# A change to a kernel

A Trainium2 kernel in Tile for eight cores. Each change is traced through the code before it is run; then its result is given, and at the end why.

## The inputs

From the reference program:

~~~python
kernel_name = 'mk_xattn_ffn_d1_seqx_r4_a789c2'
~~~

The reference program's inputs, by name, type and shape, before any split over the cores:

~~~text
x: bfloat16 [4, 512, 256]
ctx_1024: bfloat16 [4, 512, 256]
L0_xattn_Wq: bfloat16 [256, 256]
L0_xattn_bq: bfloat16 [256]
L0_xattn_Wo: bfloat16 [256, 256]
L0_xattn_bo: bfloat16 [256]
L0_ffn_gate_w: bfloat16 [8, 256]
L0_ffn_gate_b: bfloat16 [8]
L0_ffn_w1: bfloat16 [8, 256, 352]
L0_ffn_b1: bfloat16 [8, 352]
L0_ffn_w3: bfloat16 [8, 256, 352]
L0_ffn_b3: bfloat16 [8, 352]
L0_ffn_w2: bfloat16 [8, 352, 256]
L0_ffn_b2: bfloat16 [8, 256]
L0_ffn_sw1: bfloat16 [256, 352]
L0_ffn_sb1: bfloat16 [352]
L0_ffn_sw3: bfloat16 [256, 352]
L0_ffn_sb3: bfloat16 [352]
L0_ffn_sw2: bfloat16 [352, 256]
L0_ffn_sb2: bfloat16 [256]
~~~

## The kernel

This version passes the check below.

~~~python
import random
from concourse import mybir
import concourse.bass as bass
from concourse.masks import make_identity
BF = mybir.dt.bfloat16
F32 = mybir.dt.float32
U32 = mybir.dt.uint32
I32 = mybir.dt.int32
AF = mybir.ActivationFunctionType
OP = mybir.AluOpType
AX = mybir.AxisListType
ENG = mybir.EngineType
EPS = 1e-5
class Plan:
    def __init__(self, free, banks):
        self.free, self.banks, self.tasks = dict(free), [list(b) for b in banks], []
    def add(self, eng, dur, emit, deps=(), after=(), get=None, tags=None, put=None, weight=0.0, ready=0.0):
        t = dict(eng=eng, dur=dur, emit=emit, deps=list(deps), after=list(after), get=get, tags=tags, put=put,
                 weight=weight, ready=ready, start=None, n=len(self.tasks))
        self.tasks.append(t)
        return t
    @staticmethod
    def lat(a, b):
        if a["eng"] == b["eng"]:
            return {"PE": 0.0, "ACT": 0.14, "DVE": 0.12, "POOL": 0.1}[a["eng"]]
        return 0.2
    def est(self, t):
        if any(d["start"] is None for d in t["deps"] + t["after"]):
            return None
        at = max([self.free[t["eng"]], t["ready"]] + [d["start"] + d["dur"] + self.lat(d, t) for d in t["deps"]]
                 + [d["start"] + 0.001 for d in t["after"]])
        if t["get"]:
            free = [b[1] for b in self.banks if b[0] in t["tags"] and b[1] is not None]
            if not free:
                return None
            at = max(at, min(free) + 0.2)
        return at
    def run(self, noise=None, jitter=0.0):
        rank = {}
        for t in reversed(self.tasks):
            rank.setdefault(t["n"], t["dur"] + t["weight"])
            for d in t["deps"]:
                rank[d["n"]] = max(rank.get(d["n"], d["dur"] + d["weight"]), rank[t["n"]] + d["dur"] + self.lat(d, t))
        if noise:
            for n in sorted(rank):
                rank[n] += noise.uniform(-jitter, jitter)
        todo, held = list(self.tasks), {}
        while todo:
            ests = [(self.est(t), t) for t in todo]
            ests = [(a, t) for a, t in ests if a is not None]
            if not ests:
                return None
            first = min(ests, key=lambda x: x[0])
            eng = first[1]["eng"]
            at, t = max(((a, t) for a, t in ests if t["eng"] == eng and a <= first[0] + 0.1), key=lambda x: rank[x[1]["n"]])
            t["start"] = at
            if eng != "NONE":
                self.free[eng] = at + t["dur"]
            if t["get"]:
                b = min((b for b in self.banks if b[0] in t["tags"] and b[1] is not None), key=lambda b: b[1])
                b[1] = None
                held[t["get"]] = b
                t["tag"] = b[0]
            if t["put"]:
                held.pop(t["put"])[1] = at + t["dur"]
            todo.remove(t)
        return max(t["start"] + t["dur"] + t["weight"] for t in self.tasks)
    def order(self):
        return sorted(self.tasks, key=lambda t: (t["start"], t["n"]))
MID = [("PE", .13), ("DVE", .2), ("PE", .26), ("DVE", .34), ("DVE", .34), ("DVE", .08), ("ACT", .19), ("ACT", .09),
       ("DVE", .33), ("POOL", 1.19), ("POOL", .62), ("PE", .13), ("DVE", .2), ("PE", .13), ("DVE", .2), ("PE", .08), ("DVE", .08)]
ROUTE = [("DVE", .08), ("DVE", .13), ("DVE", .08), ("DVE", .08), ("DVE", .08), ("DVE", .07), ("DVE", .14), ("DVE", .14), ("DVE", .08), ("DVE", .07),
         ("PE", .07), ("DVE", .13)]
STEPS = [MID + [("ACT", .15)] + ROUTE,
         MID + [("DVE", .07), ("ACT", .15), ("DVE", .07), ("DVE", .12), ("DVE", .08), ("DVE", .08)] + ROUTE]
SILUS = ((0, 6), (6, 11), (11, 17), (17, 22), (22, 25))
ADDED = (0, 1, 2, 3, 8, 4, 5, 6, 7)
def expert_chunks(e):
    return (22, 23, 24) if e == 8 else tuple(range(352 * e // 128, (352 * e + 352 + 127) // 128))
def graph(units, started, joint, emit):
    plan = Plan(dict(PE=1.25, ACT=0.35, DVE=1.9, POOL=0.0, NONE=0.0),
                [("MB", 0.0), ("OB", 1.6), ("FB", 0.0), ("FB", 0.0)] + [("LB", 0.6)] * 4)
    def chain(j, begin, ready):
        done, last = {}, None
        for i in range(begin, len(STEPS[j])):
            eng, dur = STEPS[j][i]
            dep = [done[i - 1]] if i > begin else []
            if i == 11 and begin <= 8:
                dep = [done[8]]
            if i == 13 and begin <= 10:
                dep = [done[10], done[12]]
            bank = {}
            if eng == "PE":
                bank = dict(get=("mid", j, i), tags=("MB",))
            elif i > begin and STEPS[j][i - 1][0] == "PE" and i != 16:
                bank = dict(put=("mid", j, i - 1))
            elif i == 17 + j:
                bank = dict(put=("mid", j, 15))
            done[i] = last = plan.add(eng, dur, emit("mid", j), dep, [last] if last else [], ready=ready if i == begin else 0.0, **bank)
        return done
    c1 = chain(1, 0, 1.6)
    c0 = chain(0, 15, 1.0)
    xT = [[], [c1[12]]]
    prods = {}
    for i, (js, cs, how) in enumerate(units):
        n = len(js) * len(cs)
        key = ("u", i)
        dep = sum((xT[j] for j in js), [])
        act, dve = (.25 * n, .264 * n) if len(js) == 1 else (.35, .4)
        if how == "fold":
            dve = .07 + .135 * n
        if i < started:
            t = plan.add("NONE", 0.0, emit("none"), get=key, tags=("FB",))
        else:
            t = plan.add("PE", .133 * n, emit("mb", i), dep, get=key, tags=("LB", "FB"))
            t = plan.add("PE", (.2 if how == "fold" else .133) * n, emit("ma", i), [t])
        b = plan.add("ACT", act, emit("bias", i), [t])
        if how == "pool":
            b = plan.add("ACT", act, emit("bias1", i), [t], [b], put=key)
            b = plan.add("POOL", .28 * n, emit("pool", i), [b])
        else:
            b = plan.add("DVE", dve, emit("prod", i), [b], put=key)
        for j in js:
            for c in cs:
                prods[j, c] = b
    table = plan.add("ACT", 1.29, emit("none"), [c1[7]])
    c1[18]["deps"].append(table)
    hs = {}
    for i, (a, b) in enumerate(SILUS):
        for js in ([(0, 1)] if i in joint else [(0,), (1,)]):
            deps = [prods[j, c] for j in js for c in range(a, b) if (j, c) in prods]
            t = plan.add("ACT", .105 + .104 * (b - a) * len(js), emit("silu", js, a, b), [table] + deps)
            for j in js:
                for c in range(a, b):
                    hs[j, c] = t
    for j, ch in enumerate((c0, c1)):
        last, rw, rwT = None, ch[len(STEPS[j]) - 4], ch[len(STEPS[j]) - 1]
        for n, e in enumerate(ADDED):
            cs = expert_chunks(e)
            t = plan.add("PE", .133 * (len(cs) + (e == 8)), emit("out", j, e), {id(hs[j, c]): hs[j, c] for c in cs}.values(),
                         get=("o", j, e), tags=("OB", "MB", "FB", "LB"))
            if e == 8:
                t["deps"].append(rwT)
            last = plan.add("DVE", .34 if e == 8 else .4, emit("add", j, e, n == 0, n == 8),
                            [t, rw] + ([last] if last else []), put=("o", j, e), weight=0.0 if n < 8 else (7.5, 6.0)[j])
    return plan
NCH = 25
WARM = 5
UNITS = [
    ((0,), (2, 3), 'stt'),
    ((0,), (4, 5), 'fold'),
    ((0,), (6, 7), 'stt'),
    ((0,), (8, 9), 'stt'),
    ((0,), (10, 11), 'stt'),
    ((0,), (12, 13), 'stt'),
    ((0,), (14, 15), 'fold'),
    ((0,), (16, 17), 'stt'),
    ((0,), (18, 19), 'stt'),
    ((1,), (0, 1), 'pool'),
    ((1,), (2, 3), 'stt'),
    ((1,), (4, 5), 'stt'),
    ((1,), (6, 7), 'stt'),
    ((1,), (8, 9), 'stt'),
    ((1,), (10, 11), 'stt'),
    ((1,), (12, 13), 'pool'),
    ((1,), (14, 15), 'stt'),
    ((1,), (16, 17), 'stt'),
    ((1,), (18, 19), 'stt'),
    ((0, 1), (20,), 'pool'),
    ((0, 1), (21,), 'stt'),
    ((0, 1), (22,), 'stt'),
    ((0, 1), (23,), 'stt'),
    ((0, 1), (24,), 'pool'),
]
JOINT, SEED, JITTER = (), 339823, 0.5
GROUPS = [list(range(8))]
QLIM, KSCALE = 160.0, 0.4375
def input_shard_spec():
    return {
        "x": (("core_a", "core_b"), "hbm", None),
        "ctx_1024": (("core_a", "core_b"), None, None),
    }
def nosync(tc, a, b, why):
    tc.add_manual_dep(
        a.ins, b.ins.name,
        mybir.DependencyInfo(mybir.DependencyClass.NoSync, mybir.DependencyReason.DATA),
        reason=why,
    )
def kernel(tc, ins, outs):
    nc = tc.nc
    x, ctx = ins["x"], ins["ctx_1024"]
    Wq, bq, Wo, bo = (ins["L0_xattn_" + n] for n in ("Wq", "bq", "Wo", "bo"))
    P = {n: ins["L0_ffn_" + n] for n in ("gate_w", "gate_b", "w1", "b1", "w3", "b3", "w2", "b2", "sw1", "sb1", "sw3", "sb3", "sw2", "sb2")}
    out = outs[0]
    with (
        tc.sbuf_pool(name="cst", bufs=1) as cst,
        tc.sbuf_pool(name="wrk", bufs=2) as wrk,
        tc.psum_pool(name="ps", bufs=1) as ps,
    ):
        def T(shape, dt, name, pool=cst, **k):
            return pool.tile(shape, dt, name=name, **k)
        def SC(dt=F32):
            return scores.tile([128, 1024 if dt == F32 else 2048], dt, name="sc", tag="sc", bufs=2)
        def LB():
            return hidden.tile([128, 512], F32, name="lb", tag="lb", bufs=4)
        def FB(dt=F32):
            return ps.tile([128, 512 if dt == F32 else 1024], dt, name="fb", tag="fb", bufs=2)
        def MB(dt=F32):
            return ps.tile([128, 512 if dt == F32 else 1024], dt, name="mb", tag="mb", bufs=1)
        def OB(dt=F32):
            return ps.tile([128, 512 if dt == F32 else 1024], dt, name="ob", tag="ob", bufs=1)
        xs = T([128, 2, 256], BF, "xs")
        cx = T([128, 4, 256], BF, "cx")
        wq = T([128, 2, 256], BF, "wq")
        wo = T([128, 2, 256], BF, "wo")
        rq = T([2, 128], BF, "rq")
        rows = T([64, 128], BF, "rows")
        bob = T([128, 256], BF, "bob")
        gbb = T([128, 8], BF, "gbb")
        gw = T([8, 256], BF, "gw")
        b2a = T([128, 256], BF, "b2a")
        nc.scalar.dma_start(out=xs[:], in_=x[0].rearrange("(j p) d -> p j d", p=128))
        nc.sync.dma_start(out=cx[:], in_=ctx[0].rearrange("(j p) d -> p j d", p=128))
        nc.sync.dma_start(out=wq[:], in_=Wq[:, :].rearrange("(k p) d -> p k d", p=128))
        nc.sync.dma_start(out=rq[:], in_=bq[:].rearrange("(k p) -> k p", p=128))
        nc.scalar.preload_act_table_set("natural_log_exp_and_others")
        ident = T([128, 128], BF, "ident")
        make_identity(nc, ident[:])
        zero = T([128, 512], BF, "zero")
        nc.vector.memset(zero[:], 0.0)
        epst = T([128, 1], F32, "epst")
        nc.vector.memset(epst[:], EPS)
        mask = T([128, 8, 128], BF, "mask")
        nc.vector.memset(mask[:], 1.0)
        for hs in (0, 4):
            m = mask[:, hs:hs + 4, :]
            nc.gpsimd.affine_select(out=m, in_=m, compare_op=OP.is_ge, fill=0.0, base=-16 * hs,
                                    pattern=[[-16, 4], [0, 128]], channel_multiplier=1)
            nc.gpsimd.affine_select(out=m, in_=m, compare_op=OP.is_ge, fill=0.0, base=16 * hs + 15,
                                    pattern=[[16, 4], [0, 128]], channel_multiplier=-1)
        vaug = T([128, 4, 16, 17], BF, "vaug")
        nc.vector.memset(vaug[:, :, :, 16:17], 1.0)
        nc.vector.memset(rows[:], 0.0)
        nc.vector.memset(b2a[:], 0.0)
        ones = T([128, 128], BF, "ones")
        nc.vector.memset(ones[:], 1.0)
        ones16 = T([16, 128], BF, "ones16")
        nc.gpsimd.memset(ones16[:], 1.0)
        own = T([68, 4], BF, "own")
        nc.gpsimd.memset(own[:], 1.0)
        nc.gpsimd.affine_select(out=own[:], in_=own[:], compare_op=OP.is_ge, fill=0.0, base=0, pattern=[[-17, 4]], channel_multiplier=1)
        nc.gpsimd.affine_select(out=own[:], in_=own[:], compare_op=OP.is_ge, fill=0.0, base=16, pattern=[[17, 4]], channel_multiplier=-1)
        iota8 = T([128, 8], F32, "iota8")
        nc.gpsimd.iota(iota8[:], pattern=[[1, 8]], base=0, channel_multiplier=0, allow_small_or_imprecise_dtypes=True)
        w1 = T([128, 2, 3168], BF, "w1")
        w3 = T([128, 2, 3168], BF, "w3")
        w2 = T([128, NCH, 256], BF, "w2")
        nc.sync.dma_start(out=wo[:], in_=Wo[:, :].rearrange("(k p) d -> p k d", p=128))
        nc.sync.dma_start(out=bob[:], in_=bo[:].partition_broadcast(128))
        nc.sync.dma_start(out=gw[:], in_=P["gate_w"][:, :])
        for w, src in ((w1, "sw1"), (w3, "sw3")):
            nc.sync.dma_start(out=w[:, :, 2816:3168], in_=P[src][:, :].rearrange("(k p) h -> p k h", p=128))
        nc.sync.dma_start(out=rows[2:24, :], in_=P["b1"][:, :].flatten().rearrange("(c p) -> c p", p=128))
        nc.sync.dma_start(out=rows[24:26, :], in_=P["sb1"][0:256].rearrange("(c p) -> c p", p=128))
        nc.sync.dma_start(out=rows[26:27, 0:96], in_=P["sb1"][256:352].rearrange("(c p) -> c p", p=96))
        nc.sync.dma_start(out=rows[27:49, :], in_=P["b3"][:, :].flatten().rearrange("(c p) -> c p", p=128))
        nc.sync.dma_start(out=rows[49:51, :], in_=P["sb3"][0:256].rearrange("(c p) -> c p", p=128))
        nc.sync.dma_start(out=rows[51:52, 0:96], in_=P["sb3"][256:352].rearrange("(c p) -> c p", p=96))
        nc.sync.dma_start(out=gbb[:], in_=P["gate_b"][:].partition_broadcast(128))
        for e0 in (0, 2, 4, 6):
            for w, src in ((w1, "w1"), (w3, "w3")):
                for k in range(2):
                    nc.sync.dma_start(
                        out=w[:, k, e0 * 352:(e0 + 2) * 352].rearrange("p (e h) -> p e h", e=2),
                        in_=P[src][e0:e0 + 2, k * 128:(k + 1) * 128, :].rearrange("e p h -> p e h"),
                    )
        nc.sync.dma_start(out=w2[:, 22:24, :], in_=P["sw2"][0:256, :].rearrange("(c p) d -> p c d", p=128))
        nc.sync.dma_start(out=w2[0:96, 24, :], in_=P["sw2"][256:352, :])
        nc.sync.dma_start(out=b2a[0:8, :], in_=P["b2"][:, :])
        nc.sync.dma_start(out=b2a[8:9, :], in_=P["sb2"][:].unsqueeze(0))
        w2f = P["w2"][:, :, :].rearrange("e h d -> (e h) d")
        for a, b in ((0, 11), (11, 22)):
            nc.sync.dma_start(out=w2[:, a:b, :], in_=w2f[a * 128:b * 128, :].rearrange("(c p) d -> p c d", p=128))
        st = T([128, 2, 6], F32, "st")
        mv = T([128, 2, 2], F32, "mv")
        rstd = T([128, 2], F32, "rstd")
        xn = T([128, 2, 256], BF, "xn")
        xnT = [T([128, 2, 128], BF, f"xnT{j}") for j in range(2)]
        QT = [[T([128, 128], BF, f"QT{j}{c}") for c in range(2)] for j in range(2)]
        KT = [T([128, 512], BF, f"KT{c}") for c in range(2)]
        bqb = T([128, 2], BF, "bqb")
        bq32 = T([128, 2], F32, "bq32")
        Qb = [[[T([128, 4, 128], BF, f"Qb{j}{c}{h}") for h in range(2)] for c in range(2)] for j in range(2)]
        ctT = [T([128, 512], BF, f"ctT{k}") for k in range(2)]
        sqK = [T([128, 512], BF, f"sqK{c}") for c in range(2)]
        sqQ = [[T([128, 128], BF, f"sqQ{j}{c}") for c in range(2)] for j in range(2)]
        indK = T([128, 8], BF, "indK")
        gm = T([128, 1], F32, "gm")
        gf = T([128, 1], BF, "gf")
        gi = T([128, 1], I32, "gi")
        cB = T([128, 256], F32, "cB")
        xr = T([128, 2, 256], F32, "xr")
        U = T([128, NCH, 2, 128], BF, "U")
        H = T([128, NCH, 2, 128], BF, "H")
        rwp = [T([128, 128], BF, f"rwp{j}") for j in range(2)]
        x2 = [T([128, 256], F32, f"x2{j}") for j in range(2)]
        x2Tb = T([128, 2, 2, 128], BF, "x2T")
        x2T = [x2Tb[:, :, j, :] for j in range(2)]
        rw = [T([128, 8], F32, f"rw{j}") for j in range(2)]
        rwT = [T([128, 128], BF, f"rwT{j}") for j in range(2)]
        biasT = T([128, 64], F32, "biasT")
        gwT = T([128, 2, 8], BF, "gwT")
        for j in range(2):
            nc.gpsimd.memset(U[:, 24, j, :], 0.0)
            nc.gpsimd.memset(rwp[j][:], 0.0)
            nc.gpsimd.memset(rwp[j][:, 8:9], 1.0)
        def xstats(j):
            nc.vector.bn_stats(st[:, j, :], xs[:, j, :])
        def xaggr(j):
            nc.vector.bn_aggr(mv[:, j, :], st[:, j, :])
        def xrstd(j):
            nc.scalar.activation(rstd[:, j:j + 1], mv[:, j, 1:2], AF.Ln, bias=epst[:])
            nc.scalar.activation(rstd[:, j:j + 1], rstd[:, j:j + 1], AF.Exp, scale=-0.5)
        def xnorm(j):
            nc.vector.tensor_scalar(xn[:, j, :], xs[:, j, :], mv[:, j, 0:1], rstd[:, j:j + 1], OP.subtract, OP.mult)
        def xtrans(j, bank=MB):
            p = bank(BF)
            for k in range(2):
                nc.tensor.transpose(p[:, k * 128:(k + 1) * 128], xn[:, j, k * 128:(k + 1) * 128], ident[:])
            nc.vector.tensor_copy(xnT[j][:].rearrange("p k t -> p (k t)"), p[:, 0:256])
        def qproj(j, c, pool):
            q = pool()
            for k in range(2):
                nc.tensor.matmul(q[:, 0:128], wq[:, k, c * 128:(c + 1) * 128], xnT[j][:, k, :], start=k == 0, stop=k == 1)
            nc.vector.tensor_scalar(QT[j][c][:], q[:, 0:128], bq32[:, c:c + 1], None, OP.add)
        def qmask(j, c, h, eng):
            eng.tensor_tensor(Qb[j][c][h][:], QT[j][c][:].unsqueeze(1).to_broadcast([128, 4, 128]),
                              mask[:, 4 * h:4 * h + 4, :], OP.mult)
        def kproj(c):
            kp = FB()
            for k in range(2):
                nc.tensor.matmul(kp[:], wq[:, k, c * 128:(c + 1) * 128], ctT[k][:], start=k == 0, stop=k == 1)
            return kp
        def vproj(t2, eng):
            vp = FB()
            for t in (2 * t2, 2 * t2 + 1):
                for k in range(2):
                    nc.tensor.matmul(vp[:, (t % 2) * 256:(t % 2) * 256 + 256], ctT[k][:, t * 128:(t + 1) * 128], wq[:, k, :], start=k == 0, stop=k == 1)
            (eng.copy if eng is nc.scalar else eng.tensor_copy)(
                vaug[:, 2 * t2:2 * t2 + 2, :, 0:16], vp[:].rearrange("p (t h d) -> p t h d", t=2, d=16))
        def gwt(bank):
            rps = bank(BF)
            for k in range(2):
                nc.tensor.transpose(rps[:, 8 * k:8 + 8 * k], gw[:, k * 128:(k + 1) * 128], ident[0:8, 0:8])
            nc.vector.tensor_copy(gwT[:], rps[:, 0:16].rearrange("p (k e) -> p k e", k=2))
        def biast(bank):
            rps = bank(BF)
            nc.tensor.transpose(rps[:, 0:64], rows[:], ident[0:64, 0:64])
            nc.vector.tensor_copy(biasT[:], rps[:, 0:64])
        def residual(bank):
            cbp = bank()
            for c in range(2):
                nc.tensor.matmul(cbp[:, 0:256], bqb[:, c:c + 1].to_broadcast([128, 128]), wo[:, c, :], start=c == 0, stop=c == 1)
            nc.vector.tensor_tensor(cB[:], cbp[:, 0:256], bob[:], OP.add)
            for j in range(2):
                nc.gpsimd.tensor_tensor(xr[:, j, :], xs[:, j, :], cB[:], OP.add)
        def guard_squares():
            for c in range(2):
                nc.vector.tensor_tensor(sqK[c][:], KT[c][:], KT[c][:], OP.mult)
                for j in range(2):
                    nc.vector.tensor_tensor(sqQ[j][c][:], QT[j][c][:], QT[j][c][:], OP.mult)
        def guard_flag(bank):
            gp = bank()
            for c in range(2):
                for t in range(4):
                    i = c * 4 + t
                    nc.tensor.matmul(gp[:, i * 8:(i + 1) * 8], sqK[c][:, t * 128:(t + 1) * 128], indK[:], start=True, stop=True)
                for j in range(2):
                    i = 8 + c * 2 + j
                    nc.tensor.matmul(gp[:, i * 8:(i + 1) * 8], sqQ[j][c][:], mask[:, :, 0], start=True, stop=True)
            nc.vector.tensor_reduce(gm[:], gp[:, 0:96], AX.X, OP.max)
            nc.vector.tensor_scalar(gf[:], gm[:], QLIM, None, OP.is_gt)
        def guard_sum(bank):
            gp = bank()
            nc.tensor.matmul(gp[:, 0:1], ones[:], gf[:], start=True, stop=True)
            nc.vector.tensor_copy(gi[:], gp[:, 0:1])
        att = {}
        def S(k):
            j, s, p2 = k // 8, (k % 8) // 2, k % 2
            c, h = s // 2, s % 2
            sc = SC()
            for i in range(2):
                t = 2 * p2 + i
                nc.tensor.matmul(sc[:, i * 512:(i + 1) * 512], KT[c][:, t * 128:(t + 1) * 128],
                                 Qb[j][c][h][:].rearrange("p h q -> p (h q)"), start=True, stop=True)
            att[k] = sc
        def E(k):
            j, s, p2 = k // 8, (k % 8) // 2, k % 2
            if p2 == 0:
                att["pt", j, s] = T([128, 4, 512], BF, "pt", wrk, bufs=3)
            pt = att["pt", j, s]
            nc.scalar.activation(pt[:, 2 * p2:2 * p2 + 2, :], att.pop(k)[:].rearrange("p (t n) -> p t n", t=2), AF.Exp, scale=0.25)
        def PV(k):
            j, s = k // 8, (k % 8) // 2
            if s == 0:
                att["o", j] = OB()
            ov = att["o", j][:, 0:272].rearrange("p (h d) -> p h d", d=17)
            pt = att.pop(("pt", j, s))
            for h in range(4):
                for t in range(4):
                    nc.tensor.matmul(ov[:, 4 * s + h, :], pt[:, t, h * 128:(h + 1) * 128], vaug[:, t, 4 * s + h, :],
                                     start=t == 0, stop=t == 3)
        def normalise(at, o):
            ov = o[:, 0:272].rearrange("p (h d) -> p h d", d=17)
            rs = T([128, 16], F32, "rs", wrk)
            nc.vector.reciprocal(rs[:], ov[:, :, 16])
            nc.vector.tensor_tensor(at[:].rearrange("p (h d) -> p h d", d=16), ov[:, :, 0:16],
                                    rs[:].unsqueeze(2).to_broadcast([128, 16, 16]), OP.mult)
        def finish_attention(j, bank):
            at = att["at", j] = T([128, 256], BF, "at", wrk)
            normalise(at, att["o", j])
            with tc.If(unsafe > 0, preferred_fallthrough_block=False):
                mx = T([128, 16], F32, "mx", wrk)
                mb = T([128, 16], BF, "mb", wrk)
                mT = T([16, 128], BF, "mT", wrk)
                mm = T([16, 16, 128], BF, "mm", wrk)
                for h in range(16):
                    s = bank()
                    nc.tensor.matmul(s[:, 0:512], Qb[j][h // 8][h // 4 % 2][:, h % 4, :], KT[h // 8][:], start=True, stop=True)
                    nc.vector.tensor_reduce(mx[:, h:h + 1], s[:, 0:512], AX.X, OP.max)
                nc.vector.tensor_scalar(mb[:], mx[:], -1.0, None, OP.mult)
                tp = MB(BF)
                nc.tensor.transpose(tp[0:16, 0:128], mb[:], ident[:])
                nc.vector.tensor_copy(mT[:], tp[0:16, 0:128])
                nc.vector.tensor_tensor(mm[:], mT[:].unsqueeze(1).to_broadcast([16, 16, 128]),
                                        ident[0:16, 0:16].unsqueeze(2).to_broadcast([16, 16, 128]), OP.mult)
                o = OB()
                for s in range(4):
                    pm = T([128, 4, 512], BF, "pm", wrk, bufs=1)
                    wm = T([68, 4, 128], BF, "wm", wrk, bufs=1)
                    for t in range(4):
                        sc = bank()
                        nc.tensor.matmul(sc[:, 0:512], KT[s // 2][:, t * 128:(t + 1) * 128],
                                         Qb[j][s // 2][s % 2][:].rearrange("p h q -> p (h q)"), start=True, stop=False)
                        nc.tensor.matmul(sc[:, 0:512], ones16[:], mm[:, 4 * s:4 * s + 4, :].rearrange("p h q -> p (h q)"),
                                         start=False, stop=True)
                        nc.scalar.activation(pm[:, t, :], sc[:, 0:512], AF.Exp, scale=0.25)
                    w = MB()
                    for t in range(4):
                        nc.tensor.matmul(w[0:68, :], vaug[:, t, 4 * s:4 * s + 4, :].rearrange("p h d -> p (h d)"), pm[:, t, :],
                                         start=t == 0, stop=t == 3)
                    nc.vector.tensor_tensor(wm[:], w[0:68, :].rearrange("p (h q) -> p h q", h=4),
                                            own[:].unsqueeze(2).to_broadcast([68, 4, 128]), OP.mult)
                    for h in range(4):
                        nc.tensor.matmul(o[:, 68 * s:68 * s + 68], wm[:, h, :], ident[0:68, 0:68], start=h == 0, stop=h == 3)
                normalise(at, o)
        def mid(j):
            def turn(dst, src):
                tp = MB(BF)
                for k in range(2):
                    nc.tensor.transpose(tp[:, k * 128:(k + 1) * 128], src[:, k * 128:(k + 1) * 128], ident[:])
                yield
                nc.vector.tensor_copy(dst, tp[:, 0:256].rearrange("p (k t) -> p k t", k=2))
            at = att["at", j]
            aT = T([128, 2, 128], BF, "aT", wrk)
            yield from turn(aT[:], at)
            yield "aT"
            op = MB()
            for k in range(2):
                nc.tensor.matmul(op[:, 0:256], aT[:, k, :], wo[:, k, :], start=k == 0, stop=k == 1)
            yield
            nc.vector.tensor_tensor(x2[j][:], op[:, 0:256], xr[:, j, :], OP.add)
            s2 = T([128, 6], F32, "s2", wrk)
            m2 = T([128, 2], F32, "m2", wrk)
            r2 = T([128, 1], F32, "r2", wrk)
            yield
            nc.vector.bn_stats(s2[:], x2[j][:])
            yield
            nc.vector.bn_aggr(m2[:], s2[:])
            yield "x2"
            nc.scalar.activation(r2[:], m2[:, 1:2], AF.Ln, bias=epst[:])
            yield
            att["exp"] = nc.scalar.activation(r2[:], r2[:], AF.Exp, scale=-0.5)
            yield "r2"
            x2n = T([128, 256], BF, "x2n", wrk)
            nc.vector.tensor_scalar(x2n[:], x2[j][:], m2[:, 0:1], r2[:], OP.subtract, OP.mult)
            yield
            xf = T([128, 256], F32, "xf", wrk)
            xl = T([128, 256], BF, "xl", wrk)
            xlT = T([128, 2, 128], BF, "xlT", wrk)
            nc.gpsimd.tensor_scalar(xf[:], x2[j][:], m2[:, 0:1], r2[:], OP.subtract, OP.mult)
            yield
            nc.gpsimd.tensor_tensor(xl[:], xf[:], x2n[:], OP.subtract)
            yield "x2n"
            yield from turn(x2T[j], x2n)
            yield "x2T"
            yield from turn(xlT[:], xl)
            yield "xlT"
            lg = MB()
            for n, (v, k) in enumerate([(v, k) for v in (x2T[j], xlT) for k in range(2)]):
                nc.tensor.matmul(lg[:, 0:8], v[:, k, :], gwT[:, k, :], start=n == 0, stop=n == 3)
            nm = T([128, 1], F32, "nm", wrk)
            ex = T([128, 8], F32, "ex", wrk)
            se = T([128, 1], F32, "se", wrk)
            sm = T([128, 8], F32, "sm", wrk)
            bi = T([128, 8], F32, "bi", wrk)
            t8 = T([128, 8], F32, "t8", wrk)
            i8 = T([128, 8], U32, "i8", wrk)
            f2 = T([128, 2], F32, "f2", wrk)
            r0 = T([128, 8], F32, "r0", wrk)
            yield
            nc.vector.tensor_reduce(nm[:], lg[:, 0:8], AX.X, OP.max, negate=True)
            yield "logits"
            if j == 0:
                nc.scalar.activation(ex[:], lg[:, 0:8], AF.Exp, bias=nm[:], accum_out=se[:])
                yield "ex"
            else:
                th = T([128, 8], F32, "th", wrk)
                nh = T([128, 1], F32, "nh", wrk)
                nc.vector.tensor_scalar(nh[:], nm[:], 0.5, None, OP.mult)
                yield
                a = nc.scalar.activation(th[:], lg[:, 0:8], AF.Tanh, bias=nh[:], scale=0.5)
                nosync(tc, a, att["exp"], "tanh table after the exps")
                yield "ex"
                nc.vector.tensor_scalar(ex[:], th[:], -1.0, 1.0, OP.mult, OP.add)
                yield
                nc.vector.reciprocal(ex[:], ex[:])
                yield
                nc.vector.scalar_tensor_tensor(ex[:], th[:], 1.0, ex[:], OP.add, OP.mult)
                yield
                nc.vector.tensor_reduce(se[:], ex[:], AX.X, OP.add)
                yield
            nc.vector.reciprocal(se[:], se[:])
            yield
            nc.vector.tensor_scalar(sm[:], ex[:], se[:], None, OP.mult)
            yield
            nc.vector.tensor_tensor(bi[:], sm[:], gbb[:], OP.add)
            yield
            nc.vector.max(t8[:], bi[:])
            yield
            nc.vector.max_index(i8[:], t8[:], bi[:])
            yield
            nc.vector.tensor_copy(f2[:], i8[:, 0:2])
            yield
            nc.vector.scalar_tensor_tensor(r0[:], iota8[:], f2[:, 0:1], sm[:], OP.is_equal, OP.mult)
            yield
            nc.vector.scalar_tensor_tensor(rw[j][:], iota8[:], f2[:, 1:2], sm[:], OP.is_equal, OP.mult)
            yield
            nc.vector.tensor_tensor(rw[j][:], rw[j][:], r0[:], OP.add)
            yield
            nc.vector.tensor_copy(rwp[j][:, 0:8], rw[j][:])
            yield
            tp = MB(BF)
            nc.tensor.transpose(tp[:, 0:128], rwp[j][:], ident[:])
            yield
            nc.vector.tensor_copy(rwT[j][:], tp[:, 0:128])
            att["rw"] = 1
            yield "rw"
        class Unit:
            def __init__(self, js, cs, how):
                self.js, self.cs, self.fold = js, cs, how == "fold"
                self.m = 96 if cs == (24,) else 128
                self.out = U[:, cs[0], :, :] if len(js) == 2 else U[:, cs[0]:cs[-1] + 1, js[0], :]
                self.n = len(js) * len(cs)
                self.parts = [(cs[0], 0, 256)] if len(js) == 2 else [(c, i * 128, i * 128 + 128) for i, c in enumerate(cs)]
            def mb(self, bank):
                self.f = bank()
                self.half(self.f[:, 0:256], w3)
            def ma(self):
                self.half(self.f[:, 256:512], w1, self.fold)
            def half(self, f, wt, pre=False):
                n, c0, m = len(self.cs), self.cs[0], self.m
                if pre:
                    nc.tensor.matmul(f[:, 0:n * 128], rows[:], ident[0:64, 2 + c0:2 + c0 + n].unsqueeze(2).to_broadcast([64, n, 128]),
                                     start=True, stop=False)
                for i, (c, lo, hi) in enumerate(self.parts):
                    for k in range(2):
                        x = x2Tb[:, k, :, :].rearrange("p j t -> p (j t)") if len(self.js) == 2 else x2T[self.js[0]][:, k, :]
                        nc.tensor.matmul(f[0:m, lo:hi], wt[:, k, c * 128:c * 128 + m], x, start=k == 0 and not pre,
                                         stop=k == 1 and (not pre or i == n - 1))
            def bias(self, eng="act"):
                self.tb = T([128, 256], BF, "tb", wrk, bufs=12)
                for c, lo, hi in self.parts:
                    b, b3c = self.f[0:self.m, lo:hi], biasT[0:self.m, 27 + c:28 + c]
                    if eng == "act":
                        nc.scalar.activation(self.tb[0:self.m, lo:hi], b, AF.Identity, bias=b3c)
                    else:
                        nc.vector.tensor_scalar(self.tb[0:self.m, lo:hi], b, b3c, None, OP.add)
            def bias1(self):
                self.ta = T([128, 256], BF, "ta", wrk, bufs=4)
                for c, lo, hi in self.parts:
                    nc.scalar.activation(self.ta[0:self.m, lo:hi], self.f[0:self.m, 256 + lo:256 + hi], AF.Identity,
                                         bias=biasT[0:self.m, 2 + c:3 + c])
            def pool(self):
                v = lambda t: t[0:self.m, 0:self.n * 128].rearrange("p (c t) -> p c t", t=128)
                nc.gpsimd.tensor_tensor(self.out[0:self.m], v(self.ta), v(self.tb), OP.mult)
            def prod(self):
                m = self.m
                if self.fold:
                    nc.vector.tensor_tensor(self.out[0:m], self.f[0:m, 256:256 + self.n * 128].rearrange("p (c t) -> p c t", t=128),
                                            self.tb[0:m, 0:self.n * 128].rearrange("p (c t) -> p c t", t=128), OP.mult)
                    return
                for c, lo, hi in self.parts:
                    o = U[0:m, c, :, :].rearrange("p j t -> p (j t)") if len(self.js) == 2 else U[0:m, c, self.js[0], :]
                    nc.vector.scalar_tensor_tensor(o, self.f[0:m, 256 + lo:256 + hi], biasT[0:m, 2 + c:3 + c],
                                                   self.tb[0:m, lo:hi], OP.add, OP.mult)
        def silu(js, c0, c1):
            j0, j1 = js[0], js[-1] + 1
            a = nc.scalar.activation(H[:, c0:c1, j0:j1, :], U[:, c0:c1, j0:j1, :], AF.Silu)
            nosync(tc, a, att["exp"], "silu table after the exps")
        cuts = {352 * e // 128: (352 * e % 128, i) for i, e in enumerate((1, 2, 3, 5, 6, 7))}
        w2lo = T([128, 6, 256], BF, "w2lo")
        w2hi = T([128, 6, 256], BF, "w2hi")
        def split_w2():
            for c, (r, i) in cuts.items():
                nc.gpsimd.affine_select(out=w2lo[:, i, :], in_=w2[:, c, :], compare_op=OP.is_ge, fill=0.0,
                                        base=r - 1, pattern=[[0, 256]], channel_multiplier=-1)
                nc.gpsimd.affine_select(out=w2hi[:, i, :], in_=w2[:, c, :], compare_op=OP.is_ge, fill=0.0,
                                        base=-r, pattern=[[0, 256]], channel_multiplier=1)
        fin = [T([128, 256], BF, f"fin{j}") for j in range(2)]
        acc = [T([128, 256], F32, f"acc{j}") for j in range(2)]
        class Out:
            def __init__(self, j):
                self.j, self.o = j, {}
            def mm(self, e, bank):
                j, o = self.j, bank()
                self.o[e], lo = o, 352 * e
                if e == 8:
                    for c in (22, 23, 24):
                        m = 96 if c == 24 else 128
                        nc.tensor.matmul(o[:, 0:256], H[0:m, c, j, :], w2[0:m, c, :], start=c == 22, stop=False)
                    nc.tensor.matmul(o[:, 0:256], rwT[j][:], b2a[:], start=False, stop=True)
                    return
                cs = expert_chunks(e)
                for n, c in enumerate(cs):
                    w = w2[:, c, :]
                    if c in cuts:
                        w = (w2hi if c * 128 < lo else w2lo)[:, cuts[c][1], :]
                    nc.tensor.matmul(o[:, 0:256], H[:, c, j, :], w, start=n == 0, stop=n == len(cs) - 1)
            def add(self, e, first, last):
                j, o = self.j, self.o.pop(e)[:, 0:256]
                src, dst = x2[j] if first else acc[j], fin[j] if last else acc[j]
                if e == 8:
                    nc.vector.tensor_tensor(dst[:], o, src[:], OP.add)
                else:
                    nc.vector.scalar_tensor_tensor(dst[:], o, rw[j][:, e:e + 1], src[:], OP.mult, OP.add)
        every = [T([128, 8, 256], BF, f"every{j}") for j in range(2)]
        def send(j, fin):
            with tc.collective(replica_groups=GROUPS, shared_outs=[every[j][:]], sems=1) as cc:
                (recv,) = cc.sems
                cc.remote_dma_broadcast_einops(every[j][:], fin[:], remote_sem=recv, repeat="R p f -> S p R f")
                cc.wait_inc(recv, 16, acquire=[every[j][:]])
            nc.sync.dma_start(out=out[:].flatten_outer_dims().rearrange("(r j p) d -> p j r d", j=2, p=128)[:, j], in_=every[j][:])
        def run(g, n=1000):
            for _ in range(n):
                if next(g, "end") == "end":
                    return
        def until(g, mark):
            for m in g:
                if m == mark:
                    return
        ordered = tc.manual_schedule(engines={ENG.PE, ENG.Activation, ENG.DVE, ENG.Pool})
        ordered.__enter__()
        scores_pool = tc.psum_pool(name="scores", bufs=1)
        scores = scores_pool.__enter__()
        junk = SC()
        for i in range(WARM):
            nc.tensor.matmul(junk[:, 0:512], zero[:, 0:128], zero[:], start=True, stop=True)
        xstats(0)
        xaggr(0)
        ctp = [OB(BF), FB(BF)]
        for k in range(2):
            for t in range(4):
                nc.tensor.transpose(ctp[k][:, t * 128:(t + 1) * 128], cx[:, t, k * 128:(k + 1) * 128], ident[:])
        nc.scalar.copy(ctT[0][:], ctp[0][:, 0:512])
        nc.vector.tensor_copy(ctT[1][:], ctp[1][:, 0:512])
        xrstd(0)
        xstats(1)
        kp0 = kproj(0)
        xnorm(0)
        xtrans(0)
        nc.scalar.copy(KT[0][:], kp0[:])
        bp = OB(BF)
        nc.tensor.transpose(bp[:, 0:2], rq[:], ident[0:2, 0:2])
        xaggr(1)
        xrstd(1)
        nc.vector.tensor_copy(bq32[:], bp[:, 0:2])
        nc.vector.tensor_copy(bqb[:], bp[:, 0:2])
        qproj(0, 0, MB)
        qmask(0, 0, 0, nc.vector)
        kp1 = kproj(1)
        nc.scalar.copy(KT[1][:], kp1[:])
        vproj(0, nc.scalar)
        S(0)
        S(1)
        xnorm(1)
        qmask(0, 0, 1, nc.vector)
        E(0)
        E(1)
        vproj(1, nc.vector)
        qproj(0, 1, MB)
        xtrans(1, OB)
        qmask(0, 1, 0, nc.vector)
        S(2)
        E(2)
        S(3)
        E(3)
        qproj(1, 0, MB)
        qmask(1, 0, 0, nc.vector)
        qmask(1, 0, 1, nc.gpsimd)
        PV(1)
        S(4)
        E(4)
        qmask(0, 1, 1, nc.vector)
        qproj(1, 1, FB)
        qmask(1, 1, 0, nc.gpsimd)
        qmask(1, 1, 1, nc.gpsimd)
        S(5)
        E(5)
        nc.vector.tensor_scalar(indK[:], mask[:, :, 0], KSCALE, None, OP.mult)
        guard_squares()
        PV(3)
        residual(FB)
        S(6)
        E(6)
        guard_flag(MB)
        S(7)
        E(7)
        guard_sum(FB)
        PV(5)
        gwt(FB)
        S(8)
        E(8)
        biast(MB)
        unsafe = nc.values_load(gi[0:1, 0:1], engines=[ENG.PE, ENG.DVE, ENG.Activation], min_val=0, max_val=128)
        PV(7)
        S(9)
        E(9)
        finish_attention(0, FB)
        m0 = mid(0)
        until(m0, "aT")
        S(10)
        E(10)
        until(m0, "x2")
        S(11)
        E(11)
        PV(9)
        S(12)
        until(m0, "r2")
        E(12)
        until(m0, "x2n")
        S(13)
        E(13)
        until(m0, "x2T")
        S(14)
        E(14)
        A = [Unit((0,), (0, 1), "stt")] + [Unit(*u) for u in UNITS]
        A[0].mb(FB)
        A[0].ma()
        A[0].bias("dve")
        S(15)
        E(15)
        A[0].prod()
        PV(11)
        A[1].mb(FB)
        A[1].ma()
        PV(13)
        split_w2()
        until(m0, "xlT")
        PV(15)
        finish_attention(1, SC)
        m1 = mid(1)
        scores_pool.__exit__(None, None, None)
        hidden_pool = tc.psum_pool(name="hidden", bufs=1)
        hidden = hidden_pool.__enter__()
        bank = dict(MB=MB, OB=OB, FB=FB, LB=LB)
        gens, outs2 = [m0, m1], [Out(0), Out(1)]
        issue = dict(
            none=lambda tag: None,
            mid=lambda tag, j: next(gens[j], None),
            mb=lambda tag, i: A[i + 1].mb(bank[tag]),
            ma=lambda tag, i: A[i + 1].ma(),
            bias=lambda tag, i: A[i + 1].bias(),
            bias1=lambda tag, i: A[i + 1].bias1(),
            pool=lambda tag, i: A[i + 1].pool(),
            prod=lambda tag, i: A[i + 1].prod(),
            silu=lambda tag, js, a, b: silu(js, a, b),
            out=lambda tag, j, e: outs2[j].mm(e, bank[tag]),
            add=lambda tag, j, e, first, last: outs2[j].add(e, first, last),
        )
        plan = graph(UNITS, 1, JOINT, lambda kind, *args: (kind, args))
        plan.run(random.Random(SEED), JITTER)
        for t in plan.order():
            kind, args = t["emit"]
            issue[kind](t.get("tag"), *args)
        ordered.__exit__(None, None, None)
        hidden_pool.__exit__(None, None, None)
        send(0, fin[0])
        send(1, fin[1])
~~~

## The check

Each version is built for the chip and then run in the instruction-level simulator with its race detector on. The run must end, and the outputs must be finite and agree with the reference within bounds. A version can fail by a data race, a semaphore race, a deadlock, NaN or inf, wrong values, a read of memory that it has not written, or a refusal by the build. The simulator fills memory that was never written with NaN and refuses most reads of bytes that still belong to an earlier tile. Tile gives a tile its slot at its first write; tiles of one tag take their slots in the order in which the code first writes them, while other ready work may be reordered; a deadlock over slots is found when the kernel is built.

## Change 1, to the kernel above

~~~diff
--- before.py
+++ after.py
@@ -1,6 +1,8 @@
 import random
 from concourse import mybir
 import concourse.bass as bass
+from concourse.kernels.custom_comms.operand import get_peer_info
+from concourse.libnrt import ArmIdentity
 from concourse.masks import make_identity
 BF = mybir.dt.bfloat16
 F32 = mybir.dt.float32
@@ -180,6 +182,7 @@
         "x": (("core_a", "core_b"), "hbm", None),
         "ctx_1024": (("core_a", "core_b"), None, None),
     }
+CORES = [[ArmIdentity(n * 128 + k, n=256) for k in range(128)] for n in range(2)]
 def nosync(tc, a, b, why):
     tc.add_manual_dep(
         a.ins, b.ins.name,
@@ -645,11 +648,19 @@
                 else:
                     nc.vector.scalar_tensor_tensor(dst[:], o, rw[j][:, e:e + 1], src[:], OP.mult, OP.add)
         every = [T([128, 8, 256], BF, f"every{j}") for j in range(2)]
-        def send(j, fin):
-            with tc.collective(replica_groups=GROUPS, shared_outs=[every[j][:]], sems=1) as cc:
-                (recv,) = cc.sems
-                cc.remote_dma_broadcast_einops(every[j][:], fin[:], remote_sem=recv, repeat="R p f -> S p R f")
-                cc.wait_inc(recv, 16, acquire=[every[j][:]])
+        def send(cc):
+            for arm in tc.SwitchCoreId([ENG.Pool], n=256):
+                rank = arm.logical % 8
+                chip = {a.logical % 8: a.pa for a in CORES[arm.node_id_4] if a.logical // 8 == arm.logical // 8}
+                to = get_peer_info(arm.pa, chip[0])
+                for j in range(2):
+                    cc.remote_dma(every[j][:, rank, :], fin[j][:], remote_sem=cc.sems[j], pid=to.peer_pid,
+                                  routing_id=to.peer_routing_id, dma_engine_mask=to.peer_dma_mask)
+                if rank == 0:
+                    for j in range(2):
+                        cc.wait_inc(cc.sems[j], sum(bin(get_peer_info(pa, chip[0]).peer_dma_mask).count("1") for pa in chip.values()),
+                                    acquire=[every[j][:]])
+        def store(j):
             nc.sync.dma_start(out=out[:].flatten_outer_dims().rearrange("(r j p) d -> p j r d", j=2, p=128)[:, j], in_=every[j][:])
         def run(g, n=1000):
             for _ in range(n):
@@ -795,5 +806,7 @@
             issue[kind](t.get("tag"), *args)
         ordered.__exit__(None, None, None)
         hidden_pool.__exit__(None, None, None)
-        send(0, fin[0])
-        send(1, fin[1])
+        with tc.collective(replica_groups=GROUPS, shared_outs=[e[:] for e in every], sems=2) as cc:
+            send(cc)
+        store(0)
+        store(1)
~~~

### Trace

1. The diff, hunk by hunk.
 - Imports: `get_peer_info` and `ArmIdentity` are added. No memory is touched.
 - `CORES`: two lists of 128 identities, built in Python from `n * 128 + k` with `n=256`.
 - `send`: `send(j, fin)`, with one collective and one semaphore per `j`, becomes `send(cc)` with `SwitchCoreId([ENG.Pool], n=256)`. It touches `fin[0..1]`, `every[0..1][:, rank, :]` and `cc.sems[0..1]`.
 - `store(j)`: the output DMA leaves `send` and keeps its access patterns.
 - Tail: one collective with `shared_outs` of both `every` tiles and `sems=2`, then `store(0)` and `store(1)`.

2. Imports and `CORES`. The list runs over 0..127 and 128..255. `chip = {a.logical % 8: a.pa for a in CORES[arm.node_id_4] if a.logical // 8 == arm.logical // 8}` keeps the identities of one group of eight. For logical 0 the keys are 0..7 from logical 0..7. For logical 77 the group is 72..79 and the rank is 5. For 255 the group is 248..255 and the rank is 7. Does `CORES[arm.node_id_4]` index past 2? For 256 identities the list has two halves, and the index is in range if the attribute is `logical // 128`. Its definition is left out, so no fault can be charged to it. The chip has eight NeuronCores, by the overview in the Trainium skill, so eight keys per group agree with `GROUPS = [list(range(8))]`.

3. Shapes of the new DMA. `every[j]` is `T([128, 8, 256], BF, ...)`, so `every[j][:, rank, :]` is [128, 256] in bf16, 512 bytes per partition at offset `rank * 512`. `fin[j]` is `T([128, 256], BF, ...)`, also 512 bytes. Rank 0 fills bytes 0..511, rank 3 fills 1536..2047, rank 7 fills 3584..4095. The eight blocks cover all 4096 bytes and none overlap. Source and destination dtypes match, both lie in SBUF, and dim 0 carries the partitions. No new tile is created, so no space sum is due.

4. Are the sources complete? `fin[j]` is written by `add` with `last` true, that is `n == 8`, expert 7 in `ADDED`. That is one DVE write over all 256 columns for each `j`. The remote DMA reads `fin[j][:]` on the Pool arm. Both the write and the read name the tile, and Tile derives the read-after-write wait from tile accesses. This closes on `src, dst = x2[j] if first else acc[j], fin[j] if last else acc[j]`.

5. The destination core. In the old code `cc.remote_dma_broadcast_einops(every[j][:], fin[:], remote_sem=recv, repeat="R p f -> S p R f")` delivered each of the eight blocks to each core `S`. In the new code the peer is always the same: `to = get_peer_info(arm.pa, chip[0])`. By hand:
 - rank 0: sends `fin[0]` and `fin[1]` to chip[0], block 0.
 - rank 1: sends to chip[0], block 1.
 - rank 4: sends to chip[0], block 4.
 - rank 7: sends to chip[0], block 7.
 There is no loop over the other seven peers. The transfer is a gather into rank 0, no longer an all-gather.

6. Semaphores on rank 0. The wait is for `sum(bin(get_peer_info(pa, chip[0]).peer_dma_mask).count("1") for pa in chip.values())`, one term for each of eight senders, each the number of set bits of the mask that the same sender passes as `dma_engine_mask=to.peer_dma_mask`. Sender and waiter form the same call with the same two addresses, so the count equals one increment per engine in the mask. The old constant was 16 for eight senders, which would be two per sender; if each mask has two bits, the new sum is also 16. The mask's contents are left out, but both sides are computed from it.

7. Could one `j` satisfy the wait of the other? Each `j` uses its own semaphore, `remote_sem=cc.sems[j]` and `cc.wait_inc(cc.sems[j], ...)`, with `sems=2`. The DMA page of the Trainium skill warns that two transfers in flight on one semaphore can let a partial count pass. Here eight senders share a semaphore, but the wait is for their full total, so no subset meets it. Each sender sends once per semaphore. The semaphore question closes for rank 0.

8. Is rank 0 able to hang on its own wait? Its two sends are issued before the `if rank == 0:` waits on the same Pool stream, and the other seven cores send without waiting for data. No circular wait follows from the printed lines.

9. Ranks 1..7. The guard `if rank == 0:` leaves those arms with two sends and no `wait_inc`. Their own `cc.sems` receive nothing, so an absent wait leaves no unmatched increments. What do their `every[0]` and `every[1]` hold? Writers of `every`, searched by name: the allocation `every = [T([128, 8, 256], BF, f"every{j}") ...]` writes nothing; there is no memset; the only writer is the remote DMA of step 5, whose target is chip[0]. On rank 1 the local address of `every[j][:, 1, :]` only names the destination offset; the bytes land in rank 0's SBUF. So on seven cores all 4096 bytes per partition of both tiles are unwritten.

10. Who reads them? The tail runs `store(0)` and `store(1)` outside the switch, with no rank condition. Each is `nc.sync.dma_start(out=out[:]..., in_=every[j][:])`. On rank 0 it reads eight delivered blocks after the acquire. On ranks 1..7 the same DMA copies the whole of `every[j]`, 128 x 8 x 256 elements, to `out`. The simulator fills memory that was never written with NaN, so the full output of seven cores becomes NaN.

11. Could `out` of ranks 1..7 be irrelevant? No function that names output placement is printed; only `input_shard_spec` is. In the passing version each core stores the whole output after an all-gather, with no rank condition, which suits an output held complete by every core. If only core 0's output were compared and a NaN copy elsewhere were tolerated, the change would be sound. The printed lines do not establish that, and the check asks for finite outputs and faults a read of unwritten memory.

12. Could the unwritten read be refused earlier as another tile's bytes? `every` sits in the `cst` pool with `bufs=1` and a unique name per `j`, so no earlier tile of its tag held the slot. `shared_outs=[e[:] for e in every]` declares them as outputs of the collective, which gives Tile a writer. A plain DMA copy then carries the NaN on, and the first sign is NaN in an output more than a refused read.

13. Order on rank 0 between the arrivals and the store: `acquire=[every[j][:]]` ties the tile to the wait, and the SP store names the same tile after the collective closes. No race is seen there. On the other ranks nothing writes, so there is nothing to race with.

14. Weighing. Rank 0's gather, offsets and counts hold. The fault met on every schedule is that seven of eight cores store `every`, which only rank 0 receives; their outputs should be NaN. The neighbouring label is a read of unwritten memory; NaN in the output is the likelier report. The remaining doubt is whether any core but 0 is compared.

Verdict before the run: it produces NaN or inf (chance of passing: 27 in 100).

### Result

The version read memory that it had not written, or went out of bounds.

~~~text
concourse.bass_interp.WorkerFailure: Worker process crashed during simulation: 2 (exit code 1), 6 (exit code 1)
Worker 2 raised RuntimeError: Attempt to read data for sbuf tensor every0_245 (id: 83) accessed memory that's uninitialized
(The other workers' errors are in this exception's `raised`, and on stderr.)
~~~

## Why change 1 failed

Another version passed the same check. Against the failing version:

~~~diff
--- before.py
+++ after.py
@@ -317,6 +317,9 @@
             nc.gpsimd.memset(U[:, 24, j, :], 0.0)
             nc.gpsimd.memset(rwp[j][:], 0.0)
             nc.gpsimd.memset(rwp[j][:, 8:9], 1.0)
+        every = [T([128, 8, 256], BF, f"every{j}") for j in range(2)]
+        for j in range(2):
+            nc.gpsimd.memset(every[j][:].rearrange("p r d -> p (r d)").bitcast(F32), 0.0)
         def xstats(j):
             nc.vector.bn_stats(st[:, j, :], xs[:, j, :])
         def xaggr(j):
@@ -647,7 +650,6 @@
                     nc.vector.tensor_tensor(dst[:], o, src[:], OP.add)
                 else:
                     nc.vector.scalar_tensor_tensor(dst[:], o, rw[j][:, e:e + 1], src[:], OP.mult, OP.add)
-        every = [T([128, 8, 256], BF, f"every{j}") for j in range(2)]
         def send(cc):
             for arm in tc.SwitchCoreId([ENG.Pool], n=256):
                 rank = arm.logical % 8
~~~

The rule comes from the message: the simulator refuses a plain DMA copy's read of SBUF never written. Every core sends both `fin[j]` to one place, `to = get_peer_info(arm.pa, chip[0])`, into `every[j][:, rank, :]`. Core 0 of the group receives all eight blocks; the other seven receive none, and nothing else writes `every`. Yet `store(0)` and `store(1)` run on all cores with `in_=every[j][:]`.

Only rank 0 announces counts. `cc.wait_inc` merely declares them, and the join pads the other arms up to the largest, so ranks 1 to 7 do not hang: their stores go on and read 4096 unwritten bytes per partition. Worker 2 stopped at `every0_245`, likely in `store(0)`; worker 6 crashed too.

In the first kernel the same store was protected by the broadcast, which filled all eight blocks on every core.

The repair moves `every` up and adds `nc.gpsimd.memset(...bitcast(F32), 0.0)`: 1024 fp32 words cover the 2048 bf16 elements per partition. This silences the check and delivers nothing: ranks 1 to 7 now store zeros, and the check accepts that. Without the memset, on a chip ranks 1 to 7 would store whatever bytes `every` happened to hold, in outputs which that pass indicates are not compared, while rank 0's gather is unaffected, so likely only the checker objects (not run).

The trace in hindsight. The cause was reached, in steps 5, 9 and 10, but the predicted symptom was not the reported one. Step 10, "the full output of seven cores becomes NaN", and step 12, "the first sign is NaN in an output more than a refused read", are false: worker 2's read was refused as uninitialized. Step 14 repeats that ranking. Step 8's "waits on the same Pool stream" is false: `cc.wait_inc` declares a count and holds no engine by default; its no-hang conclusion stands. Step 9's "receive nothing" holds only for remote increments: the join pads the arms of ranks 1 to 7 up to rank 0's count, and that padding is why their stores do not hang. Step 12's claim that `shared_outs` gives a writer was a guess. Steps 2 and 6 left `node_id_4` and the mask contents open; the passing version keeps both. Step 11's doubt is settled so far: zeros on seven cores pass, so those outputs are evidently not compared, yet the unwritten read still fails. The 512 and 4096 bytes recount correctly.

To carry over. When an all-gather is narrowed to a gather on one core, list on each other core who still reads the receive buffer, and check that an unconditional store does not read bytes which no sender or memset writes there.
